# A change to a kernel

A Trainium2 kernel in raw Bass. Each change is traced through the code before it is run; then its result is given, and at the end why.

## The inputs

From the reference program:

~~~python
kernel_name = 'mk_recurrent_d2_jaxref_r8_9a9610'
~~~

The reference program's inputs, by name, type and shape:

~~~text
L0_attn_x: float32 [8, 512, 128]
L0_attn_W_dq: float32 [64, 128]
L0_attn_W_uq: float32 [128, 64]
L0_attn_W_dkv: float32 [64, 128]
L0_attn_W_uk: float32 [128, 64]
L0_attn_W_uv: float32 [128, 64]
L0_attn_W_o: float32 [128, 128]
L0_ffn_w1: float32 [8, 128, 64]
L0_ffn_b1: float32 [8, 64]
L0_ffn_w2: float32 [8, 64, 128]
L0_ffn_b2: float32 [8, 128]
L0_ffn_centroids: float32 [8, 128]
L0_ffn_w_route: float32 [8, 128]
L1_attn_Wk: float32 [64, 128]
L1_attn_bk: float32 [64]
L1_attn_Wv: float32 [128, 128]
L1_attn_bv: float32 [128]
L1_attn_Wq: float32 [64, 128]
L1_attn_bq: float32 [64]
L1_attn_gamma: float32 [128]
L1_attn_beta: float32 [128]
L1_ffn_weight: float32 [128, 128]
~~~

## The kernel

This version passes the check below. Parts that the changes do not touch are left out, as marked.

~~~python
from contextlib import ExitStack
import concourse.bass as bass
from concourse import mybir
ALU = mybir.AluOpType
ACT = mybir.ActivationFunctionType
F32 = mybir.dt.float32
BF16 = mybir.dt.bfloat16
AX_X = mybir.AxisListType.X
P = 128
HEADS, HD = 16, 8
EXPERTS, HID = 8, 64
DS = 64
VK = 128 + DS
# ... lines 14 to 16 left out
NEG = -1e30
PARTS = 3
QUAD = 32
STACK_DMAS, WRITE_DMAS = 4, 6
PAIRS = PARTS * PARTS * HD
MAXROW = 96
# ... lines 23 to 25 left out
FILLS, FH, FW = 2, 8, 16
# ... lines 27 to 31 left out
A_PIECES = ("xnt", "q", "k", "logits", "gt", "m_rows0", "h0", "h1", "h2", "h3", "v", "gb0", "gb1", "gb2", "gb3", "m_rows1", "out")
# ... lines 33 to 35 left out
PLAN = {
# ... lines 37 to 47 left out
LAST_PLAN = {
# ... lines 49 to 58 left out
    (5, 9): ["prev:c_y2", "last:lev_d2"], (6, 0): ["prev:c_r3", "last:lev_a3"], (6, 1): ["prev:c_u3", "last:lev_d3", "last:lev_a4"],
    (6, 2): ["prev:c_y3", "last:lev_d4"], (6, 3): ["prev:c_out", "last:lev_a5"], (6, 4): ["last:lev_d5"], (6, 5): ["last:lev_a6"],
    (6, 6): ["last:lev_d6"], (6, 7): ["last:c_u0"], (6, 8): ["last:c_y0"], (6, 9): ["last:c_r1"], (7, 0): ["last:c_u1", "last:c_y1"],
# ... lines 62 to 70 stand in the diff
PLAN_CURRENT = ("gb0", "gb1", "gb2", "gb3", "out", "pv0", "pv1", "pv2", "yt", "x1", "m_rows1", "zero_state")
SEQUENCES = 8
class SecondLayer:
# ... lines 74 to 84 left out
        self.rhs, self.u_sb, self.state = squares
        self.stats, self.mv, self.vare, self.rstd = small
        self.ps_c0, self.ps_c1 = banks
class Seq:
    def __init__(self, c):
        self.c, self.parity = c, c % 2
# ... lines 91 to 94 left out
def iteration(second, nxt, cur, prev, older, plan=PLAN):
    for step in range(1 + max(at[0] for at in plan)):
        for u in range(UNITS):
# ... lines 98 to 103 stand in the diff
                if of is not None:
                    yield name, (of, step) if name in ("pv0", "pv1") else (of, step - 1) if name in ("pv2", "yt") else (of,)
def schedule():
# ... lines 107 to 113 stand in the diff
    yield from iteration(None, *seqs[:SEQUENCES - 5:-1])
    yield from iteration(None, None, *seqs[:SEQUENCES - 4:-1], plan=LAST_PLAN)
def numbers(pieces, last_apart=False):
# ... lines 117 to 123 left out
A_NUMBER = numbers(A_PIECES)
# ... lines 125 to 128 left out
def two_layers(nc, x_in, W_dq, W_uq, W_dkv, W_uk, W_uv, W_o, w1_in, b1_in, w2_in, b2_in, cent_in, route_in,
               Wk_in, bk_in, Wv_in, bv_in, Wq_in, bq_in, gamma_in, beta_in, sign_in, out):
    SEQS, TOK, D = x_in.shape
    NT = TOK // P
    QL = W_dq.shape[0]
    KVL = W_dkv.shape[0]
    NC = EXPERTS * HID // P
    assert D == P and NT == 4 and SEQS == SEQUENCES and NC == 4
    with ExitStack() as ctx:
# ... lines 138 to 143 left out
        ps_s = psum("ps_s", [P, 2, 512])
        ps_e = psum("ps_e", [P, 2, 512])
        ps_v = psum("ps_v", [P, 512])
        ps_a = psum("ps_a", [P, 512])
        ps_c0 = psum("ps_c0", [P, 512])
        ps_c1 = psum("ps_c1", [P, 512])
        ident = sb("ident", [P, P])
        identb = sb("identb", [P, P], BF16)
        negmask = sb("negmask", [P, P], BF16)
# ... lines 153 to 160 left out
        nat = {n: sb("nat_" + n, s) for n, s in (
            ("dq", [QL, P]), ("uq", [P, QL]), ("dkv", [KVL, P]), ("uk", [P, KVL]), ("uv", [P, KVL]), ("o", [P, P]),
            ("wk", [DS, P]), ("wv", [P, P]), ("wq", [DS, P]), ("sg", [P, P]), ("cent", [EXPERTS, P]))}
        uqT = sb("uqT", [QL, P])
        oT = sb("oT", [P, P])
        wqeT = sb("wqeT", [P, P])
        keffT = sb("keffT", [KVL, P])
        veff = sb("veff", [KVL, P])
        w_q = sb("w_q", [P, P])
        w_k = sb("w_k", [P, P])
        w_v = sb("w_v", [P, P])
        rw = sb("rw", [2 * EXPERTS, P])
        rwT = sb("rwT", [P, 2 * EXPERTS])
        cent_ss = sb("cent_ss", [EXPERTS, 1])
        cent_sq = sb("cent_sq", [EXPERTS, P])
        cent_rn = sb("cent_rn", [EXPERTS, 2])
        w1s = sb("w1s", [P, EXPERTS, HID])
        vecs = sb("vecs", [NC + 4, P])
        vecT = sb("vecT", [P, NC + 4])
# ... lines 180 to 184 left out
        wkT = sb("wkT", [P, P])
        wqT = sb("wqT", [P, P])
        wvk = sb("wvk", [P, VK])
# ... lines 188 to 190 left out
        vkbias = sb("vkbias", [P, VK])
# ... lines 192 to 202 left out
        xnT = [sb(f"xnT{p}", [P, TOK]) for p in range(2)]
# ... lines 204 to 206 left out
        parts = [sb(n, [P, PARTS, TOK], BF16) for n in ("qparts", "kparts")]
        rest = [xn[:, :, :].rearrange("p i d -> p (i d)"), sb("krest", [P, TOK])[:, :]]
# ... lines 209 to 219 left out
        gparts = sb("gparts", [P, NT, PARTS, QUAD], BF16)
        gT = sb("gT", [MAXROW, TOK], BF16)
        hid = sb("hid", [P, NC, TOK])
        tG = sb("tG", [P, TOK])
        cand = sb("cand", [P, NT, HEADS, 3])
        nm = sb("nm", [P, NT, HALF_HEADS])
        nmrest = sb("nmrest", [P, NT, HALF_HEADS])
        mparts = sb("mparts", [P, NT, PARTS, 32], BF16)
# ... lines 228 to 235 left out
        body = SecondLayer([tile3(sb(f"second{n}", [P, TOK])[:, :]) for n in range(SecondLayer.TILES3)],
# ... lines 237 to 242 left out
        last = SecondLayer([t.rearrange("p a (x d) -> p (a x) d", d=P) for t in done[:SecondLayer.TILES3]],
                           [t.rearrange("p a c -> p (a c)") for t in done[SecondLayer.TILES3:SecondLayer.TILES3 + SecondLayer.TILES2]],
                           parts[0][:, :, :].rearrange("p r q -> p (r q)").bitcast(F32).rearrange("p (i d) -> p i d", i=NT),
                           [rest[1][:, P * n:P * n + P] for n in range(3)], small, (ps_s[:, 0, :], ps_s[:, 1, :]))
        max_scratch = nc.dram_tensor("max_scratch", (PARTS * 32, TOK), BF16).ap()
# ... lines 248 to 254 stand in the diff
        stats0 stats1 stats2 mv0 mv1 mv2 var0 var1 var2 rstd0 rstd1 rstd2 norm0 norm1 norm2
        ss_ready ssm_ready rn_ready hi_ready mid_ready parts_ready
# ... lines 257 to 261 left out
        S = {n: sem(n) for n in names}
        second_names = """c0_filled c0_emptied c1_filled c1_emptied stats1 stats2 mv1 mv2 var1 var2 rstd1 rstd2 norm1 norm2
        diag_ready dtmp_ready inv1_ready invt_ready pair_ready blocks_ready tf_ready syg_ready out_ready stored""".split()
        body.S = S
        last.S = {n: sem("last_" + n) for n in second_names}
# ... lines 267 to 273 left out
        def bcast(ap, axis, n):
            ap = ap.unsqueeze(axis)
            shape = list(ap.shape)
            shape[axis] = n
            return ap.to_broadcast(shape)
        def run(pieces):
            for name, at in schedule():
                if name in pieces:
                    pieces[name](*at)
        x_view = x_in.rearrange("b (i p) d -> b p i d", p=P)
# ... lines 284 to 309 stand in the diff
            sp.wait_ge(S["ones_ready"], 1)
            for p in range(2):
                sp.dma_start(kst[p][PAIRS:SROWS, :, :], bcast(ones_bf[:, :], 1, HEADS)).then_inc(S["ones_loaded"], 16)
            def dram(view, b):
                return view[b.c]
            def load_residual(b):
                after(sp, S["x1_ready"], b.count(1, 0))
                sp.dma_start(x_res[:, :, :], dram(x_view, b)).then_inc(S["res_loaded"], 16)
            def load_x(b):
                if b.c == 0:
                    return
                sp.wait_ge(S["parts_ready"], b.count(2, -1))
                sp.dma_start(xn[:, :, :], dram(x_view, b)).then_inc(S["x_loaded"], 16)
            def write_parts(b, n):
                after(sp, S[f"stack_loaded1_{b.parity}"], 16 * STACK_DMAS * (b.c // 2))
                for r, ready in enumerate(("hi_ready", "mid_ready", "parts_ready")):
                    sp.wait_ge(S[ready], b.count(2, n + 1))
                    to = (q_scratch[b.parity][:, r], k_scratch[b.parity][r])[n]
                    sp.dma_start(to.rearrange("d h q -> h d q"), parts[n][:, r, :]).then_inc(S["scratch_written"], 16)
            def load_stacks(b, half):
                heads = slice(HALF_HEADS * half, HALF_HEADS * (half + 1))
                span = slice(HALF_HEADS * TOK * half, HALF_HEADS * TOK * (half + 1))
                loaded = S[f"stack_loaded{half}_{b.parity}"]
                after(sp, S["e_filled"], b.count(GROUPS * UNITS, GROUPS * UNITS * (half - 3) // 2))
                sp.wait_ge(S["scratch_written"], 16 * b.count(WRITE_DMAS, WRITE_DMAS))
# ... lines 335 to 349 left out
            def c_out(b):
                r, o = second_layer(b)
                sp.wait_ge(r.S["out_ready"], o.count(1, 1))
                sp.dma_start(dram(out_view, b), r.out_sb[:, :, :]).then_inc(r.S["stored"], 16)
# ... lines 354 to 356 left out
            sp.wait_ge(body.S["stored"], 16 * (SEQS - 1))
            sp.wait_ge(last.S["stored"], 16)
        @block.gpsimd
        def _(pool):
            g = nc.gpsimd
            steps = [0]
            def chain(ins):
                steps[0] += 1
                ins.then_inc(S["mask_step"], 1)
                pool.wait_ge(S["mask_step"], steps[0])
            chain(g.memset(b2f[:, :], 0.0))
            chain(g.memset(vecs[:, :], 0.0))
            chain(g.memset(vkrow[:, :], 0.0))
            g.memset(halfpow[:, :], -0.5).then_inc(S["small_zeroed"], 1)
            chain(g.memset(ident[:, :], 0.0))
# ... lines 372 to 390 stand in the diff
                g.tensor_tensor(cent_rn[:, 1:2], cent_rn[:, 0:1], halfpow[0:EXPERTS, 0:1], ALU.pow).then_inc(S["cent_rn_ready"], 1)
            def masks():
                chain(g.memset(vaug[:, :, :, :], 0.0))
                for odd in range(FILLS):
                    chain(g.memset(vaug[:, :, odd:HEADS:FILLS, FW * odd + HD:FW * odd + HD + 1], 1.0))
                chain(g.memset(pick[:, :, :], 0.0))
                for r in range(PARTS):
                    chain(g.affine_select(out=pick[:, :, :].rearrange("p c (a f) -> p c a f", a=2),
# ... lines 399 to 404 stand in the diff
                full = body.hn
                low = full[:, 0, :].rearrange("p (n a) -> p n a", a=2)[:, :, 0]
                chain(g.memset(full[:, :, :], 0.0))
                chain(g.memset(low, 1.0))
                chain(g.affine_select(out=low, in_=low, compare_op=ALU.is_equal, fill=0.0, base=-1,
                                      pattern=[[-2, P // 2]], channel_multiplier=1))
# ... lines 411 to 415 left out
                for lv in range(1, IN_SQUARE + 1):
# ... lines 417 to 420 left out
                    chain(g.affine_select(out=second, in_=second, compare_op=ALU.is_ge, fill=0.0, base=0,
                                          pattern=[[-2 * w, nb], [0, w]], channel_multiplier=1))
                    chain(g.affine_select(out=second, in_=second, compare_op=ALU.is_ge, fill=0.0, base=w - 1,
                                          pattern=[[2 * w, nb], [0, w]], channel_multiplier=-1))
# ... lines 425 to 429 left out
                pool.sem_inc(S["masks_ready"], 1)
            def ln_rstd(n, b):
                r, o = second_layer(b) if n else (body, b)
                pool.wait_ge(r.S[f"mv{n}"], o.count(NT, NT))
# ... lines 434 to 442 stand in the diff
                g.tensor_tensor(parts[n][:, 2, :], rest[n], parts[n][:, 1, :], ALU.subtract).then_inc(S["parts_ready"], 1)
            def token_norms(b):
# ... lines 445 to 449 left out
            def gates(b):
# ... lines 451 to 453 left out
                g.tensor_copy(rows(0), bcast(gate[:, :, :], 2, PARTS)).then_inc(S["ghi_ready"], 1)
                pool.wait_ge(S["ghi_ready"], b.count(1, 1))
                g.tensor_tensor(grest[:, :, :], gate[:, :, :], gparts[:, :, 0, 0:EXPERTS], ALU.subtract).then_inc(S["grest_ready"], 1)
                pool.wait_ge(S["grest_ready"], b.count(1, 1))
                g.tensor_copy(rows(1), bcast(grest[:, :, :], 2, PARTS)).then_inc(S["gmid_ready"], 1)
                pool.wait_ge(S["gmid_ready"], b.count(1, 1))
                g.tensor_tensor(rows(2), bcast(grest[:, :, :], 2, PARTS), rows(1), ALU.subtract).then_inc(S["gparts_ready"], 1)
            def m_parts(b, half):
                H = HALF_HEADS
                pool.wait_ge(S["nm_ready"], b.count(2, half + 1))
                if half:
                    pool.wait_ge(S["a_filled"], A_NUMBER[b.c, "m_rows0"] + 1)
                elif b.c > 0:
                    pool.wait_ge(S["a_filled"], A_NUMBER[b.c - 1, "m_rows1"] + 1)
# ... lines 468 to 482 left out
            def c_gram(b):
                r, o = second_layer(b)
                pool.wait_ge(r.S["diag_ready"], o.count(P // SQ, P // SQ))
                g.tensor_tensor(r.a_sq, r.diag, bcast(low_sq[:, :], 1, NT), ALU.mult).then_inc(r.S["dtmp_ready"], 1)
                pool.wait_ge(r.S["dtmp_ready"], o.count(1, 1))
                g.tensor_tensor(r.inv_sq, bcast(eye_sq[:, :], 1, NT), r.a_sq, ALU.subtract).then_inc(r.S["inv1_ready"], 1)
                g.tensor_tensor(r.pair_up[:, 0, :, :], r.diag, bcast(up_sq[:, 0, :], 1, NT), ALU.mult).then_inc(r.S["pair_ready"], 1)
# ... lines 490 to 492 left out
            def c_out(b):
# ... lines 494 to 499 left out
                g.tensor_tensor(r.out_sb[:, :, :], x1[b.parity][:, :, :], r.syg[:, :, :], ALU.add).then_inc(r.S["out_ready"], 1)
            def zero_state(b):
                pool.wait_ge(S["e_filled"], b.count(GROUPS * UNITS, 0))
                g.memset(last.state, 0.0)
                g.memset(last.invT, 0.0)
                g.memset(last.inv_lo, 0.0).then_inc(last.S["blocks_ready"], 1)
# ... lines 506 to 550 stand in the diff
                r, o = second_layer(b)
                after(pe, r.S["c0_emptied"], C0_NUMBER[b.c, n])
            def c1_fill(b, n):
# ... lines 554 to 557 left out
            def xnt(b):
                a_fill(b, "xnt")
                pe.wait_ge(S["norm0"], b.count(NT, NT))
# ... lines 561 to 571 stand in the diff
            def logits(b):
                a_fill(b, "logits")
                for i in range(NT):
                    last = mm(ps_a[:, 16 * i:16 * i + 16], xnT[b.parity][:, tok(i)], rwT[:, :], start=True, stop=True)
                last.then_inc(S["a_filled"], 1)
            def gt(b):
                a_fill(b, "gt")
                pe.wait_ge(S["gparts_ready"], b.count(1, 1))
                for i in range(NT):
                    last = tr(ps_a[:, :].bitcast(BF16)[0:MAXROW, tok(i)],
                              gparts[:, i, :, :].rearrange("p r e -> p (r e)"), identb[:, :])
                last.then_inc(S["a_filled"], 1)
            def h(b, c):
# ... lines 585 to 590 stand in the diff
            def out_piece(b):
                a_fill(b, "out")
                pe.wait_ge(S["b2_ready"], PARTS)
                for i in range(NT):
                    for c in range(NC):
                        mm(ps_a[:, tok(i)], hid[:, c, tok(i)], w2s[:, c, :], start=(i == 0 and c == 0), stop=False,
                           skip_group_check=True)
                    last = mm(ps_a[:, tok(i)], gT[:, tok(i)], b2s[:, :], start=False, stop=True, skip_group_check=True)
                last.then_inc(S["a_filled"], 1)
            def m_rows(b, half):
                a_fill(b, f"m_rows{half}")
                pe.wait_ge(S["mparts_ready"], b.count(2, half + 1))
                for i in range(NT):
                    last = tr(ps_a[:, :].bitcast(BF16)[0:PARTS * 32, tok(i)],
                              mparts[:, i, :, :].rearrange("p r h -> p (r h)"), identb[:, :])
                last.then_inc(S["a_filled"], 1)
            def unit(cur, nxt, grp, u):
                if nxt is not None:
# ... lines 609 to 614 stand in the diff
                after(pe, S["e_emptied"], b.count(GROUPS * UNITS, UNITS * grp + u - 1))
                if grp % 2 == 0 and u == 0:
                    pe.wait_ge(S["mrow_loaded"], b.count(32, 8 * grp + 16))
# ... lines 618 to 630 left out
            def s_unit(b, grp, u):
                q, k = qst[b.parity], kst[b.parity]
                bank = u % 2
                after(pe, S["s_emptied"], b.count(GROUPS * UNITS, UNITS * grp + u - 1))
                if grp % 2 == 0 and u == 0:
                    pe.wait_ge(S[f"stack_loaded{grp // 2}_{b.parity}"], 16 * STACK_DMAS * (b.c // 2 + 1))
# ... lines 637 to 718 left out
            def lev_a(b, lv):
# ... lines 720 to 729 left out
                else:
                    pe.wait_ge(r.S["blocks_ready"], blocks_moved(b))
                    for i in range(NT):
                        last = mm(r.ps_c0[H:P, H * i:H * i + H], r.gram[0:H, i, H:P], r.inv_lo[0:H, i, :], start=True, stop=True,
                                  skip_group_check=True)
# ... lines 735 to 738 left out
            def lev_d(b, lv):
# ... lines 740 to 752 left out
                else:
                    for i in range(NT):
                        last = mm(r.ps_c1[0:H, H * i:H * i + H], r.a_hi[H:P, i, :], r.invT[H:P, i, H:P], start=True, stop=True,
                                  skip_group_check=True)
# ... lines 757 to 775 left out
            def c_y(b, c):
# ... lines 777 to 785 left out
                else:
                    mm(r.ps_c0[:, 0:P], r.vk[:, c, VK - P:VK], r.u_sb[:, :], start=True, stop=True).then_inc(r.S["c0_filled"], 1)
            pieces = {"xnt": xnt, "q": lambda b: qk(b, 0), "k": lambda b: qk(b, 1), "v": v, "logits": logits, "gt": gt,
# ... lines 789 to 793 left out
            for lv in range(1, LEVELS):
                pieces[f"lev_a{lv}"] = lambda b, lv=lv: lev_a(b, lv)
                pieces[f"lev_d{lv}"] = lambda b, lv=lv: lev_d(b, lv)
            for c in range(NT):
# ... lines 798 to 840 stand in the diff
                r, o = second_layer(b)
                act.wait_ge(r.S["c0_filled"], C0_NUMBER[b.c, n] + 1)
# ... lines 843 to 845 left out
            def xnt(b):
                a_full(b, "xnt")
                copy(xnT[b.parity][:, :], ps_a[:, :]).then_inc(S["a_emptied"], 1)
                after(act, S["rn_ready"], b.count(1, 0))
                for i in range(NT):
                    af(tG[:, i * P:(i + 1) * P], xn[:, i, :], ACT.Square, accum_out=ss[:, i:i + 1]).then_inc(S["ss_ready"], 1)
# ... lines 852 to 860 stand in the diff
                copy(vaug[:, :, 1:HEADS:FILLS, FW:FW + HD], by_turn[:, :, :, 1, :]).then_inc(S["a_emptied"], 1)
            def gates(b):
                act.wait_ge(S["dlt_ready"], b.count(1, 1))
                af(ex[:, :, :], dlt[:, :, :], ACT.Exp).then_inc(S["ex_ready"], 1)
            def gt(b):
                a_full(b, "gt")
                copy(gT[:, :], ps_a[:, :].bitcast(BF16)[0:MAXROW, 0:TOK]).then_inc(S["a_emptied"], 1)
            def h(b, c):
                a_full(b, f"h{c}")
                after(act, S["gelu_ready"], b.count(1, 0))
                af(hid[:, c, :], ps_a[:, :], ACT.Identity, bias=vecT[:, c:c + 1]).then_inc(S["a_emptied"], 1)
            def gelu(b):
                act.wait_ge(S["a_emptied"], A_NUMBER[b.c, "h3"] + 1)
                af(hid[:, :, :], hid[:, :, :], ACT.Gelu).then_inc(S["gelu_ready"], 1)
            def out_piece(b):
                a_full(b, "out")
                af(tG[:, :], ps_a[:, :], ACT.Tanh).then_inc(S["tg_ready"], 1)
            def m_rows(b, half):
                a_full(b, f"m_rows{half}")
                after(act, S["mscratch_written"], b.count(32, 16 * half))
                copy(mrow[:, :], ps_a[:, :].bitcast(BF16)[0:PARTS * 32, 0:TOK]).then_inc(S["a_emptied"], 1)
            def unit(cur, nxt, grp, u):
# ... lines 883 to 924 left out
            def lev_d(b):
                r, o = second_layer(b)
                act.wait_ge(r.S["invt_ready"], o.count(IN_SQUARE + 2, IN_SQUARE + 1))
                for n in range(P // SQ):
                    sq = slice(SQ * n, SQ * n + SQ)
                    copy(r.invT[sq, :, sq], r.invT_sq[sq, :, :]).then_inc(r.S["blocks_ready"], 1)
            def c_ffn(b):
# ... lines 932 to 934 left out
                af(r.tF[:, :], r.ps_c1[:, :], ACT.Tanh).then_inc(r.S["tf_ready"], 1)
            def c_u(b, c):
                r, o = second_layer(b)
                c0_full(b, f"c_u{c}")
                copy(r.u_sb[:, :], r.ps_c0[:, 0:P]).then_inc(r.S["c0_emptied"], 1)
            pieces = {"xnt": xnt, "q": lambda b: split_hi(b, 0), "k": lambda b: split_hi(b, 1), "v": v, "gates": gates, "gt": gt,
                      "gelu": gelu, "out": out_piece, "m_rows0": lambda b: m_rows(b, 0), "m_rows1": lambda b: m_rows(b, 1), "pv2": pv, "c_xn2t": c_xn2t, "c_ht": c_ht, "c_kt": c_kt,
                      "c_qt": c_qt, "c_gram": c_gram, "c_ffn": c_ffn}
            for c in range(NC):
                pieces[f"h{c}"] = lambda b, c=c: h(b, c)
                pieces[f"c_u{c}"] = lambda b, c=c: c_u(b, c)
# ... lines 946 to 952 stand in the diff
            def prepare():
                dve.wait_ge(S["loaded"], LOADED)
# ... lines 955 to 959 left out
                vec.tensor_tensor(b2r[:, 1, :], b2r[:, 0, :], b2p[:, 0, :], ALU.subtract).then_inc(S["prep_out2"], 1)
# ... lines 961 to 963 left out
                vec.tensor_tensor(b2p[:, 2, :], b2r[:, 1, :], b2p[:, 1, :], ALU.subtract).then_inc(S["prep_out2"], 1)
                dve.wait_ge(S["prep_out2"], 6)
# ... lines 966 to 974 stand in the diff
                r, o = second_layer(b)
                dve.wait_ge(r.S["c0_filled"], C0_NUMBER[b.c, n] + 1)
# ... lines 977 to 979 left out
            def ln_stats(n, b):
                r, o = second_layer(b) if n else (body, b)
                if n == 0:
                    dve.wait_ge(S["x_loaded"], o.count(16, 16))
                    src = xn
                elif n == 1:
                    dve.wait_ge(S["x1_ready"], b.count(1, 1))
                    src = x1[b.parity]
                else:
                    dve.wait_ge(r.S["norm1"], o.count(NT, NT))
                    src = r.xn2
                for i in range(NT):
                    vec.bn_stats(r.stats[n][:, i, :], src[:, i, :]).then_inc(r.S[f"stats{n}"], 1)
# ... lines 993 to 995 left out
            def ln_norm(n, b):
                r, o = second_layer(b) if n else (body, b)
                src, dst = ((xn, xn), (x1[b.parity], r.xn2), (r.xn2, r.hn))[n]
# ... lines 999 to 1005 left out
                for i in range(NT):
                    vec.tensor_scalar(dst[:, i, :], src[:, i, :], r.mv[n][:, i, 0:1], r.rstd[n][:, i:i + 1], ALU.subtract, ALU.mult)\
                        .then_inc(r.S[f"norm{n}"], 1)
# ... lines 1009 to 1015 stand in the diff
                lg = ps_a[:, 0:2 * EXPERTS * NT].rearrange("p (i e) -> p i e", i=NT)
                vec.tensor_tensor(coss[:, :, :], lg[:, :, 0:EXPERTS], bcast(rn[:, :], 2, EXPERTS), ALU.mult).then_inc(S["cos_ready"], 1)
                dve.wait_ge(S["cos_ready"], b.count(1, 1))
                vec.tensor_tensor(logit[:, :, :], lg[:, :, EXPERTS:2 * EXPERTS], coss[:, :, :], ALU.add).then_inc(S["a_emptied"], 1)
                dve.wait_ge(S["a_emptied"], A_NUMBER[b.c, "logits"] + 1)
                for i in range(NT):
                    vec.max(top8[:, i, :], logit[:, i, :]).then_inc(S["top_ready"], 1)
            def gates(b):
# ... lines 1024 to 1036 left out
                vec.tensor_tensor(gate[:, :, :], gm[:, :, :], bcast(grec[:, :], 2, EXPERTS), ALU.mult).then_inc(S["gate_ready"], 1)
# ... lines 1038 to 1040 left out
                vec.tensor_tensor(hid[:, c, :], hid[:, c, :], ps_a[:, :], ALU.mult).then_inc(S["a_emptied"], 1)
# ... lines 1042 to 1046 left out
            def unit(cur, nxt, mgrp, u):
# ... lines 1048 to 1053 left out
                h0 = head_of(mgrp, hds[0])
# ... lines 1055 to 1066 left out
            def yt(b, grp):
                fill = grp // FILLS
# ... lines 1069 to 1099 left out
            def lev_d(b, lv):
                r, o = second_layer(b)
                H = P // 2
                def bank(t, rows, width):
# ... lines 1104 to 1136 left out
            def c_y(b, c):
                r, o = second_layer(b)
                if c == 0:
                    c0_full(b, f"c_y{c}")
                    vec.tensor_copy(r.state[DS:P, :], r.ps_c0[DS:P, 0:P]).then_inc(r.S["c0_emptied"], 1)
                elif c < NT - 1:
                    c0_full(b, f"c_y{c}")
                    vec.tensor_tensor(r.state[DS:P, :], r.state[DS:P, :], r.ps_c0[DS:P, 0:P], ALU.add).then_inc(r.S["c0_emptied"], 1)
# ... lines 1145 to 1149 left out
            pieces = {"ln1_stats": lambda b: ln_stats(0, b), "ln2_stats": lambda b: ln_stats(1, b), "ln3_stats": lambda b: ln_stats(2, b),
# ... lines 1151 to 1153 left out
            for c in range(NC):
                pieces[f"gb{c}"] = lambda b, c=c: gb(b, c)
                pieces[f"c_r{c}"] = lambda b, c=c: c_r(b, c)
                pieces[f"c_y{c}"] = lambda b, c=c: c_y(b, c)
            for lv in range(1, LEVELS):
# ... lines 1159 to 1165 stand in the diff
S_SLOT = [0, 0, 0, 0, 1, 1, 1, 1, 1, 2]
_INS = ["L0_attn_x", "L0_attn_W_dq", "L0_attn_W_uq", "L0_attn_W_dkv", "L0_attn_W_uk", "L0_attn_W_uv", "L0_attn_W_o",
# ... lines 1168 to 1187 left out
~~~

## The check

Each version is built for the chip and then run in the instruction-level simulator with its race detector on. The run must end, and the outputs must be finite and agree with the reference within bounds. A version can fail by a data race, a semaphore race, a deadlock, NaN or inf, wrong values, a read of memory that it has not written, or a refusal by the build. The simulator fills memory that was never written with NaN and refuses most reads of bytes that still belong to an earlier tile.

## Change 1, to the kernel above

~~~diff
--- before.py
+++ after.py
@@ -62,9 +62,12 @@
     (7, 1): ["last:c_r2"], (7, 2): ["last:c_u2"], (7, 3): ["last:c_y2"], (7, 4): ["last:c_r3"], (7, 5): ["last:c_u3"],
     (7, 6): ["last:c_y3"], (7, 7): ["last:c_out"],
 }
-HEAD = [(name, 0) for name in ("ln1_stats", "ln1_rstd", "ln1_norm", "xnt", "q", "k", "rn_first")] + [
-    ("prepare", None), ("load_x", 1), ("stacks0", 0), ("stacks1", 0)] + [
-    (name, 1) for name in ("ln1_stats", "ln1_rstd", "ln1_norm", "xnt", "q", "k", "stacks0", "stacks1")] + [("masks", None)]
+HEAD = [("weights", None), ("ln1_stats", 0), ("ln1_rstd", 0), ("constants", None), ("ln1_norm", 0), ("xnt", 0), ("q", 0), ("k", 0),
+        ("rn_first", 0), ("load_x", 1), ("stacks0", 0), ("stacks1", 0), ("prepare", None), ("logits", 0), ("ln1_stats", 1), ("ln1_rstd", 1),
+        ("h0", 0), ("ln1_norm", 1), ("xnt", 1), ("gates", 0), ("q", 1), ("h1", 0), ("k", 1), ("stacks0", 1), ("stacks1", 1), ("h2", 0),
+        ("h3", 0), ("gt", 0), ("gelu", 0), ("masks", None), ("busy", None)]
+FIRST_PLAN = {(2, 0): ["m_parts0"], (2, 4): ["m_rows0"], (2, 5): ["masks2"], (3, 2): ["v"], (4, 0): ["m_parts1"]}
+PLAN_COMMON = ("masks2",)
 PLAN_SECOND = ("load_x", "ln1_stats", "ln1_rstd", "ln1_norm", "xnt", "q", "k", "stacks0", "stacks1")
 PLAN_NEXT = ("rn", "logits", "gates", "gt", "h0", "h1", "h2", "h3", "gelu", "v", "m_parts0", "m_rows0", "m_parts1")
 PLAN_OLDER = ("c_y2", "c_r3", "c_u3", "c_y3", "c_out")
@@ -98,6 +101,9 @@
             if step < GROUPS:
                 yield "unit", (cur, nxt, step, u)
             for name in plan.get((step, u), []):
+                if name in PLAN_COMMON:
+                    yield name, ()
+                    continue
                 of = second if name in PLAN_SECOND else nxt if name in PLAN_NEXT else \
                     cur if name in PLAN_CURRENT or name.startswith("last:") else older if name in PLAN_OLDER else prev
                 name = name.removeprefix("last:").removeprefix("prev:")
@@ -107,7 +113,7 @@
     seqs = [Seq(c) for c in range(SEQUENCES)]
     for name, c in HEAD:
         yield name, () if c is None else (seqs[c],)
-    yield from iteration(None, seqs[0], None, None, None)
+    yield from iteration(None, seqs[0], None, None, None, plan=FIRST_PLAN)
     yield "settle", ()
     for t in range(2, SEQUENCES):
         yield from iteration(*(seqs[t - behind] if t >= behind else None for behind in range(5)))
@@ -248,7 +254,7 @@
         q_scratch = nc.dram_tensor("q_scratch", (2, HD, PARTS, HEADS, TOK), BF16).ap()
         k_scratch = nc.dram_tensor("k_scratch", (2, PARTS, HD, HEADS, TOK), BF16).ap()
         names = """const_ready mask_step loaded ones_ready ones_loaded prep_pe prep_out prep_out2 prep_sign small_zeroed b2_ready
-        first_loaded cent_ss_ready cent_rn_ready masks_ready
+        q_loaded k_loaded cent_ss_ready cent_rn_ready masks_ready
         x_loaded res_loaded scratch_written stack_loaded0_0 stack_loaded1_0 stack_loaded0_1 stack_loaded1_1 mscratch_written mrow_loaded stored
         a_filled a_emptied c0_filled c0_emptied c1_filled c1_emptied pv_used yt_filled v_emptied v_ready
         s_filled s_emptied e_filled e_emptied
@@ -284,26 +290,26 @@
         out_view = out.rearrange("b (i p) d -> b p i d", p=P)
         def row(v):
             return v.rearrange("(o d) -> o d", o=1)
-        first_loads = [
-            (nat["uq"][:, :], W_uq), (nat["o"][:, :], W_o), (nat["dq"][:, :], W_dq), (nat["dkv"][:, :], W_dkv), (nat["uk"][:, :], W_uk),
-            (nat["uv"][:, :], W_uv), (nat["cent"][:, :], cent_in)]
+        q_loads = [(nat["uq"][:, :], W_uq), (nat["dq"][:, :], W_dq)]
+        k_loads = [(nat["uk"][:, :], W_uk), (nat["dkv"][:, :], W_dkv)]
         loads = [
-            (rw[EXPERTS:2 * EXPERTS, :], route_in), (w1s[:, :, :], w1_in.rearrange("e d f -> d e f")),
+            (nat["cent"][:, :], cent_in), (rw[EXPERTS:2 * EXPERTS, :], route_in), (nat["o"][:, :], W_o), (nat["uv"][:, :], W_uv),
+            (w1s[:, :, :], w1_in.rearrange("e d f -> d e f")),
             (w2s[:, :, :], w2_in.rearrange("(c a) f d -> (a f) c d", a=2)),
-            (nat["wk"][:, :], Wk_in), (nat["wv"][:, :], Wv_in), (nat["wq"][:, :], Wq_in), (nat["sg"][:, :], sign_in)]
+            (nat["wk"][:, :], Wk_in), (nat["wq"][:, :], Wq_in), (nat["wv"][:, :], Wv_in), (nat["sg"][:, :], sign_in)]
         zero_loads = [(b2f[QUAD * r + EXPERTS * n:QUAD * r + EXPERTS * (n + 1), :], b2_in) for r in range(PARTS) for n in range(PARTS)] + [
             (vecs[0:NC, :], b1_in.rearrange("(c a) f -> c (a f)", a=2)), (vecs[NC:NC + 1, :], row(gamma_in)),
             (vecs[NC + 1:NC + 2, :], row(beta_in)), (vecs[NC + 2:NC + 3, DS:P], row(bk_in)), (vecs[NC + 3:NC + 4, DS:P], row(bq_in)),
             (vkrow[:, 0:P], row(bv_in)), (vkrow[:, P:P + DS], row(bk_in))]
-        FIRST_LOADED = 16 * len(first_loads)
+        Q_LOADED, K_LOADED = 16 * len(q_loads), 16 * len(k_loads)
         LOADED = 16 * (len(loads) + len(zero_loads))
         @block.sync
         def _(sp):
             sp.dma_start(xn[:, :, :], x_view[0]).then_inc(S["x_loaded"], 16)
-            for dst, src in first_loads:
-                sp.dma_start(dst, src).then_inc(S["first_loaded"], 16)
-            for dst, src in loads:
-                sp.dma_start(dst, src).then_inc(S["loaded"], 16)
+            for dst, src in q_loads:
+                sp.dma_start(dst, src).then_inc(S["q_loaded"], 16)
+            for dst, src in k_loads:
+                sp.dma_start(dst, src).then_inc(S["k_loaded"], 16)
             sp.wait_ge(S["small_zeroed"], 1)
             for dst, src in zero_loads:
                 sp.dma_start(dst, src).then_inc(S["loaded"], 16)
@@ -372,19 +378,20 @@
             chain(g.affine_select(out=ident[:, :], in_=ident[:, :], compare_op=ALU.not_equal, fill=1.0, base=0,
                                   pattern=[[-1, P]], channel_multiplier=1))
             chain(g.tensor_copy(identb[:, :], ident[:, :]))
+            g.memset(body.state, 0.0).then_inc(S["const_ready"], 1)
             chain(g.memset(ones_row[:, :], 1.0))
             g.memset(ones_bf[:, :], 1.0).then_inc(S["ones_ready"], 1)
-            g.memset(body.state, 0.0).then_inc(S["const_ready"], 1)
-            chain(g.memset(negmask[:, :], 0.0))
-            chain(g.affine_select(out=negmask[:, :], in_=negmask[:, :], compare_op=ALU.is_ge, fill=NEG, base=0,
-                                  pattern=[[-1, P]], channel_multiplier=1))
-            for n, t in enumerate((wkT[:, 0:DS], wqT[:, 0:DS])):
-                g.memset(t, 0.0).then_inc(S["const_ready"], 1)
-                pool.wait_ge(S["const_ready"], n + 2)
-            chain(g.memset(cand[:, :, :, :], -3e38))
-            chain(g.memset(mparts[:, :, :, :], 0.0))
-            chain(g.memset(gparts[:, :, :, :], 0.0))
-            g.memset(gT[:, :], 0.0).then_inc(S["const_ready"], 1)
+            def constants():
+                chain(g.memset(negmask[:, :], 0.0))
+                chain(g.affine_select(out=negmask[:, :], in_=negmask[:, :], compare_op=ALU.is_ge, fill=NEG, base=0,
+                                      pattern=[[-1, P]], channel_multiplier=1))
+                for n, t in enumerate((wkT[:, 0:DS], wqT[:, 0:DS])):
+                    g.memset(t, 0.0).then_inc(S["const_ready"], 1)
+                    pool.wait_ge(S["const_ready"], n + 2)
+                chain(g.memset(cand[:, :, :, :], -3e38))
+                chain(g.memset(mparts[:, :, :, :], 0.0))
+                chain(g.memset(gparts[:, :, :, :], 0.0))
+                g.memset(gT[:, :], 0.0).then_inc(S["const_ready"], 1)
             def centroids():
                 pool.wait_ge(S["cent_ss_ready"], 1)
                 chain(g.tensor_scalar(cent_rn[:, 0:1], cent_ss[:, :], NORM_EPS * NORM_EPS, None, ALU.max))
@@ -399,6 +406,8 @@
                                           in_=pick[:, :, :].rearrange("p c (a f) -> p c a f", a=2),
                                           compare_op=ALU.not_equal, fill=1.0, base=-EXPERTS * r,
                                           pattern=[[-2, NC], [-1, 2], [0, HID]], channel_multiplier=1))
+                pool.sem_inc(S["masks_ready"], 1)
+            def masks2():
                 chain(g.memset(strict[:, :], 1.0))
                 chain(g.affine_select(out=strict[:, :], in_=strict[:, :], compare_op=ALU.is_gt, fill=0.0, base=0,
                                       pattern=[[1, P]], channel_multiplier=-1))
@@ -434,9 +443,9 @@
                 g.tensor_scalar(r.vare[n][:, :], r.mv[n][:, :, 1], LN_EPS, None, ALU.add).then_inc(r.S[f"var{n}"], 1)
                 pool.wait_ge(r.S[f"var{n}"], o.count(1, 1))
                 g.tensor_tensor(r.rstd[n][:, :], r.vare[n][:, :], halfpow[:, :], ALU.pow).then_inc(r.S[f"rstd{n}"], 1)
-                if n == 0 and b.c == 0:
-                    centroids()
             def split_rest(n, b):
+                if b.c == 0 and n == 1:
+                    return
                 pool.wait_ge(S["a_emptied"], A_NUMBER[b.c, ("q", "k")[n]] + 1)
                 g.tensor_copy(parts[n][:, 1, :], rest[n]).then_inc(S["mid_ready"], 1)
                 pool.wait_ge(S["mid_ready"], b.count(2, n + 1))
@@ -506,45 +515,60 @@
             run({"ln1_rstd": lambda b: ln_rstd(0, b), "ln2_norm": lambda b: ln_rstd(1, b), "ln3_norm": lambda b: ln_rstd(2, b),
                        "q": lambda b: split_rest(0, b), "k": lambda b: split_rest(1, b), "rn_first": token_norms, "rn": lambda b: token_norms(b) if b.c > 0 else None, "gates": gates,
                        "m_parts0": lambda b: m_parts(b, 0), "m_parts1": lambda b: m_parts(b, 1), "x1": x1_piece, "c_gram": c_gram, "c_out": c_out,
-                       "zero_state": zero_state, "masks": masks})
+                       "zero_state": zero_state, "masks": masks, "masks2": masks2, "constants": constants,
+                       "prepare": centroids})
         @block.tensor
         def _(pe):
             mm, tr = nc.tensor.matmul, nc.tensor.transpose
             pe.wait_ge(S["const_ready"], 1)
-            pe.wait_ge(S["first_loaded"], FIRST_LOADED)
             done = [0]
             def prep(ins):
                 done[0] += 1
                 ins.then_inc(S["prep_pe"], 1)
             def ready(n):
                 pe.wait_ge(S["prep_out"], n)
-            prep(tr(ps_a[0:QL, 0:P], nat["uq"][:, :], ident[:, :]))
-            prep(tr(ps_c0[:, 0:P], nat["o"][:, :], ident[:, :]))
-            ready(2)
-            prep(mm(ps_c1[:, 0:P], uqT[:, :], nat["dq"][:, :], start=True, stop=True))
-            prep(mm(ps_a[:, 0:P], nat["dq"][:, :], uqT[:, :], start=True, stop=True))
-            prep(mm(ps_c0[0:KVL, 0:P], nat["uv"][:, :], oT[:, :], start=True, stop=True))
-            ready(5)
-            prep(mm(ps_c1[0:KVL, 0:P], nat["uk"][:, :], wqeT[:, :], start=True, stop=True))
-            prep(mm(ps_c0[:, 0:P], nat["dkv"][:, :], veff[:, :], start=True, stop=True))
-            ready(7)
-            prep(mm(ps_a[:, 0:P], nat["dkv"][:, :], keffT[:, :], start=True, stop=True))
-            ready(8)
+            def keep_busy(n):
+                for _ in range(n):
+                    mm(ps_e[:, 1, :].rearrange("p (a c) -> p a c", c=P), identb[:, :], bcast(identb[:, :], 1, 4), start=True, stop=True,
+                       skip_group_check=True)
+            def weights():
+                keep_busy(3)
+                pe.wait_ge(S["q_loaded"], Q_LOADED)
+                prep(tr(ps_s[0:QL, 0, 0:P], nat["uq"][:, :], ident[:, :]))
+                keep_busy(1)
+                ready(1)
+                prep(mm(ps_s[:, 1, 0:P], uqT[:, :], nat["dq"][:, :], start=True, stop=True))
+                prep(mm(ps_e[:, 0, 0:P], nat["dq"][:, :], uqT[:, :], start=True, stop=True))
+                keep_busy(1)
+                ready(2)
+                pe.wait_ge(S["k_loaded"], K_LOADED)
+                prep(mm(ps_c0[0:KVL, 0:P], nat["uk"][:, :], wqeT[:, :], start=True, stop=True))
+                keep_busy(2)
+                ready(4)
+                prep(mm(ps_c1[:, 0:P], nat["dkv"][:, :], keffT[:, :], start=True, stop=True))
+                keep_busy(2)
+                ready(5)
             def prepare():
                 pe.wait_ge(S["const_ready"], 4)
                 pe.wait_ge(S["loaded"], LOADED)
-                pe.wait_ge(S["ones_loaded"], 32)
                 prep(tr(ps_c0[:, 0:DS], nat["wk"][:, :], ident[0:DS, 0:DS]))
+                prep(tr(ps_c0[:, P:2 * P], nat["o"][:, :], ident[:, :]))
                 prep(tr(ps_c1[:, 0:DS], nat["wq"][:, :], ident[0:DS, 0:DS]))
-                prep(tr(ps_v[:, 0:NC + 4], vecs[:, :], ident[0:NC + 4, 0:NC + 4]))
+                prep(tr(ps_c1[:, P:P + NC + 4], vecs[:, :], ident[0:NC + 4, 0:NC + 4]))
                 prep(tr(ps_s[:, 0, 0:P], nat["wv"][:, :], ident[:, :]))
                 prep(tr(ps_s[:, 1, 0:P], nat["sg"][:, :], ident[:, :]))
                 prep(mm(ps_e[:, 0, 0:VK], ones_row[:, :], vkrow[:, :], start=True, stop=True))
-                ready(17)
-                prep(tr(ps_e[:, 1, 0:2 * EXPERTS], rw[:, :], ident[0:2 * EXPERTS, 0:2 * EXPERTS]))
+                keep_busy(4)
+                ready(PREP_RW)
+                prep(tr(ps_s[:, 0, 0:2 * EXPERTS], rw[:, :], ident[0:2 * EXPERTS, 0:2 * EXPERTS]))
+                prep(mm(ps_s[0:KVL, 1, 0:P], nat["uv"][:, :], oT[:, :], start=True, stop=True))
+                keep_busy(3)
+                ready(PREP_OUT - 1)
+                prep(mm(ps_e[:, 0, 0:P], nat["dkv"][:, :], veff[:, :], start=True, stop=True))
+            def settle():
+                pe.wait_ge(S["masks_ready"], 2)
+                pe.wait_ge(S["ones_loaded"], 32)
                 ready(PREP_OUT)
-            def settle():
-                pe.wait_ge(S["masks_ready"], 1)
             def a_fill(b, n):
                 after(pe, S["a_emptied"], A_NUMBER[b.c, n])
             def c0_fill(b, n):
@@ -561,11 +585,19 @@
                 for i in range(NT):
                     last = tr(ps_a[:, tok(i)], xn[:, i, :], ident[:, :])
                 last.then_inc(S["a_filled"], 1)
+                if b.c < 2:
+                    keep_busy(2)
             def qk(b, n):
-                a_fill(b, ("q", "k")[n])
-                mm(ps_a[:, :], (w_q, w_k)[n][:, :], xnT[b.parity][:, :], start=True, stop=True).then_inc(S["a_filled"], 1)
+                bank = ps_a
+                if b.c == 0 and n == 1:
+                    bank = ps_v
+                else:
+                    a_fill(b, ("q", "k")[n])
+                mm(bank[:, :], (w_q, w_k)[n][:, :], xnT[b.parity][:, :], start=True, stop=True).then_inc(S["a_filled"], 1)
             def v(b):
                 a_fill(b, "v")
+                if b.c == 0:
+                    ready(PREP_OUT)
                 for i in range(NT):
                     last = mm(ps_a[:, tok(i)], xnT[b.parity][:, tok(i)], w_v[:, :], start=True, stop=True)
                 last.then_inc(S["a_filled"], 1)
@@ -585,6 +617,8 @@
                 a_fill(b, f"h{c}")
                 mm(ps_a[:, :], w1s[:, 2 * c:2 * c + 2, :].rearrange("p e f -> p (e f)"), xnT[b.parity][:, :], start=True, stop=True)\
                     .then_inc(S["a_filled"], 1)
+                if b.c == 0:
+                    keep_busy(2)
             def gb(b, c):
                 a_fill(b, f"gb{c}")
                 mm(ps_a[:, :], pick[:, c, :], gT[:, :], start=True, stop=True).then_inc(S["a_filled"], 1)
@@ -609,6 +643,8 @@
                     s_unit(nxt, grp, u)
                 if cur is not None:
                     e_unit(cur, grp, u)
+                else:
+                    keep_busy(1)
             def e_unit(b, grp, u):
                 q, k = qst[b.parity], kst[b.parity]
                 bank = u % 2
@@ -798,43 +834,45 @@
                 pieces[f"c_r{c}"] = lambda b, c=c: c_r(b, c)
                 pieces[f"c_u{c}"] = lambda b, c=c: c_u(b, c)
                 pieces[f"c_y{c}"] = lambda b, c=c: c_y(b, c)
-            run(pieces | {"unit": unit, "prepare": prepare, "settle": settle})
+            run(pieces | {"unit": unit, "weights": weights, "prepare": prepare, "settle": settle, "busy": lambda: keep_busy(8)})
         @block.scalar
         def _(act):
             af = nc.scalar.activation
             copy = nc.scalar.copy
             sqrt_hd = float(HD) ** 0.5
-            act.wait_ge(S["first_loaded"], FIRST_LOADED)
-            af(cent_sq[:, :], nat["cent"][:, :], ACT.Square, accum_out=cent_ss[:, :]).then_inc(S["cent_ss_ready"], 1)
+            for dst, src in loads:
+                act.dma_start(dst, src).then_inc(S["loaded"], 16)
             def prep(n, dst, src, scale=None):
                 act.wait_ge(S["prep_pe"], n)
                 (copy(dst, src) if scale is None else nc.scalar.mul(dst, src, scale)).then_inc(S["prep_out"], 1)
-            prep(1, uqT[:, :], ps_a[0:QL, 0:P])
-            prep(2, oT[:, :], ps_c0[:, 0:P])
-            prep(3, wqeT[:, :], ps_c1[:, 0:P])
-            prep(4, w_q[:, :], ps_a[:, 0:P], 1.0 / sqrt_hd)
-            prep(5, veff[:, :], ps_c0[0:KVL, 0:P])
-            prep(6, keffT[:, :], ps_c1[0:KVL, 0:P])
-            prep(7, w_v[:, :], ps_c0[:, 0:P])
-            prep(8, w_k[:, :], ps_a[:, 0:P])
+            def weights():
+                prep(1, uqT[:, :], ps_s[0:QL, 0, 0:P])
+                prep(2, wqeT[:, :], ps_s[:, 1, 0:P])
+                prep(3, w_q[:, :], ps_e[:, 0, 0:P], 1.0 / sqrt_hd)
+                prep(4, keffT[:, :], ps_c0[0:KVL, 0:P])
+                prep(5, w_k[:, :], ps_c1[:, 0:P])
             def prepare():
                 act.wait_ge(S["loaded"], LOADED)
                 act.wait_ge(S["const_ready"], 4)
-                prep(9, wkT[:, DS:P], ps_c0[:, 0:DS])
-                prep(9, wvk[:, P:P + DS], ps_c0[:, 0:DS])
-                prep(10, wqT[:, DS:P], ps_c1[:, 0:DS])
-                prep(11, vecT[:, :], ps_v[:, 0:NC + 4])
-                act.wait_ge(S["prep_out"], 12)
+                af(cent_sq[:, :], nat["cent"][:, :], ACT.Square, accum_out=cent_ss[:, :]).then_inc(S["cent_ss_ready"], 1)
+                prep(7, wkT[:, DS:P], ps_c0[:, 0:DS])
+                prep(7, wvk[:, P:P + DS], ps_c0[:, 0:DS])
+                prep(9, wqT[:, DS:P], ps_c1[:, 0:DS])
+                prep(9, vecT[:, :], ps_c1[:, P:P + NC + 4])
+                act.wait_ge(S["prep_out"], 9)
                 nc.scalar.mul(bq_lr[:, :], vecT[:, NC + 3:NC + 4], LR).then_inc(S["prep_out"], 1)
-                prep(12, wvk[:, 0:P], ps_s[:, 0, 0:P])
-                act.wait_ge(S["prep_pe"], 13)
+                prep(10, wvk[:, 0:P], ps_s[:, 0, 0:P])
+                act.wait_ge(S["prep_pe"], 11)
                 af(sgT[:, :], ps_s[:, 1, 0:P], ACT.Sign).then_inc(S["prep_sign"], 1)
                 act.wait_ge(S["prep_sign"], 1)
                 nc.scalar.mul(sgT[:, :], sgT[:, :], 0.5).then_inc(S["prep_out"], 1)
-                prep(14, vkbias[:, :], ps_e[:, 0, 0:VK])
+                prep(7, oT[:, :], ps_c0[:, P:2 * P])
                 act.wait_ge(S["cent_rn_ready"], 1)
                 nc.scalar.mul(rw[0:EXPERTS, :], nat["cent"][:, :], cent_rn[:, 1:2]).then_inc(S["prep_out"], 1)
-                prep(15, rwT[:, :], ps_e[:, 1, 0:2 * EXPERTS])
+                prep(12, vkbias[:, :], ps_e[:, 0, 0:VK])
+                prep(13, rwT[:, :], ps_s[:, 0, 0:2 * EXPERTS])
+                prep(14, veff[:, :], ps_s[0:KVL, 1, 0:P])
+                prep(15, w_v[:, :], ps_e[:, 0, 0:P])
             def a_full(b, n):
                 act.wait_ge(S["a_filled"], A_NUMBER[b.c, n] + 1)
             def c0_full(b, n):
@@ -852,9 +890,11 @@
             def split_hi(b, n):
                 a_full(b, ("q", "k")[n])
                 after(act, S["scratch_written"], 16 * b.count(WRITE_DMAS, 0))
-                copy(parts[n][:, 0, :], ps_a[:, :]).then_inc(S["hi_ready"], 1)
+                copy(parts[n][:, 0, :], (ps_v if b.c == 0 and n == 1 else ps_a)[:, :]).then_inc(S["hi_ready"], 1)
             def v(b):
                 a_full(b, "v")
+                if b.c == 0:
+                    act.wait_ge(S["masks_ready"], 1)
                 after(act, S["pv_used"], b.count(3 * GROUPS, 0))
                 by_turn = ps_a[:, :].rearrange("p (i h t d) -> p i h t d", i=NT, t=FILLS, d=HD)
                 copy(vaug[:, :, 0:HEADS:FILLS, 0:HD], by_turn[:, :, :, 0, :]).then_inc(S["v_ready"], 1)
@@ -946,7 +986,7 @@
             for lv in range(1, LEVELS):
                 pieces[f"lev_a{lv}"] = lambda b, lv=lv: lev_a(b, lv)
             pieces[f"lev_d{IN_SQUARE}"] = lev_d
-            run(pieces | {"unit": unit, "prepare": prepare})
+            run(pieces | {"unit": unit, "weights": weights, "prepare": prepare})
         @block.vector
         def _(dve):
             vec = nc.vector
@@ -966,9 +1006,9 @@
                 for r in range(PARTS):
                     vec.tensor_copy(b2s[QUAD * r:QUAD * (r + 1), :], b2p[QUAD * r:QUAD * (r + 1), r, :]).then_inc(S["b2_ready"], 1)
                 dve.wait_ge(S["const_ready"], 4)
+            def settle():
+                dve.wait_ge(S["masks_ready"], 2)
                 dve.wait_ge(S["prep_out"], PREP_OUT)
-            def settle():
-                dve.wait_ge(S["masks_ready"], 1)
             def a_full(b, n):
                 dve.wait_ge(S["a_filled"], A_NUMBER[b.c, n] + 1)
             def c0_full(b, n):
@@ -1009,7 +1049,15 @@
             def split_rest(b, n):
                 dve.wait_ge(S["hi_ready"], b.count(2, n + 1))
                 after(dve, S["parts_ready"], b.count(2, 0))
-                vec.tensor_tensor(rest[n], ps_a[:, :], parts[n][:, 0, :], ALU.subtract).then_inc(S["a_emptied"], 1)
+                bank = ps_v if b.c == 0 and n == 1 else ps_a
+                vec.tensor_tensor(rest[n], bank[:, :], parts[n][:, 0, :], ALU.subtract).then_inc(S["a_emptied"], 1)
+                if b.c == 0 and n == 1:
+                    dve.wait_ge(S["a_emptied"], A_NUMBER[0, "k"] + 1)
+                    dve.wait_ge(S["mid_ready"], 1)
+                    vec.tensor_copy(parts[1][:, 1, :], rest[1]).then_inc(S["mid_ready"], 1)
+                    dve.wait_ge(S["mid_ready"], 2)
+                    dve.wait_ge(S["parts_ready"], 1)
+                    vec.tensor_tensor(parts[1][:, 2, :], rest[1], parts[1][:, 1, :], ALU.subtract).then_inc(S["parts_ready"], 1)
             def logits(b):
                 a_full(b, "logits")
                 dve.wait_ge(S["rn_ready"], b.count(1, 1))
@@ -1159,7 +1207,7 @@
                 pieces[f"lev_d{lv}"] = lambda b, lv=lv: lev_d(b, lv)
                 pieces[f"lev_a{lv}"] = lambda b, lv=lv: lev_a(b, lv)
             run(pieces | {"unit": unit, "prepare": prepare, "settle": settle})
-PREP_OUT = 18
+PREP_OUT, PREP_RW = 18, 14
 S_UNIT = [(i, (P * i, P * i + P), (0, 1, 2, 3)) for i in range(4)] + [
     (1, (0, 128), (0, 1, 2, 3)), (2, (0, 256), (0, 1)), (2, (0, 256), (2, 3)),
     (3, (0, 256), (0, 1)), (3, (0, 256), (2, 3)), (3, (256, 384), (0, 1, 2, 3))]
~~~

### Trace

1. Hunks in order.
 - HEAD is reordered, with new pieces `weights`, `constants` and `busy`. `FIRST_PLAN` and `PLAN_COMMON` are new, and the first iteration uses `FIRST_PLAN`.
 - Semaphore `first_loaded` becomes `q_loaded` and `k_loaded`.
 - The `loads` DMAs move to the ACT queue.
 - Pool: `const_ready` step 1 comes earlier, `constants()` and `masks2()` are split off, centroids move to `prepare`, and k of sequence 0 is skipped in `split_rest`.
 - PE: prep is rebuilt over ps_s, ps_e, ps_c0 and ps_c1. `keep_busy` writes ps_e bank 1, and k of sequence 0 uses ps_v.
 - ACT: prep is renumbered, and `v` waits for `masks_ready`.
 - DVE: the `PREP_OUT` wait moves to settle, and DVE does the k split of sequence 0. `PREP_RW` is 14.

2. Loads. `q_loads` and `k_loads` hold two DMAs each, so both targets are 32. `LOADED` is computed from the lists, and both queues increment `loaded`. Can a partial count satisfy a wait? Every printed wait uses the full total, so no. The ACT-queue destinations (`nat`, `rw[8:16]`, `w1s`, `w2s`) have no printed memset before them. The zero loads still follow `small_zeroed`.

3. `weights`, run by hand. PE waits `const_ready >= 1`. That increment comes from `body.state`, behind the chained `ident` and `identb`, so `keep_busy` reads written bf16.
 - uq goes to ps_s bank 0 (prep_pe 1), and ACT writes uqT (prep_out 1).
 - `ready(1)`, then ps_s bank 1 (2) and ps_e bank 0 (3). ACT writes wqeT (2) and w_q (3).
 - `ready(2)` and `k_loaded`, then ps_c0 (4), and ACT writes keffT (4).
 - `ready(4)`, then ps_c1 (5), and ACT writes w_k (5); `ready(5)` follows.
 The `keep_busy` output is 4 x 128 fp32, exactly one bank, and it is never ps_e bank 0.

4. PE `prepare`. wk goes to ps_c0 (6), o to ps_c0 (7), wq to ps_c1 (8), vecs to ps_c1 (9), wv to ps_s bank 0 (10), sg to ps_s bank 1 (11), vkrow to ps_e bank 0 (12). Does ACT read ps_c0 or ps_c1 while PE writes a neighbouring column of the same bank? The Trainium skill's PSUM page calls that a collision. ACT waits 7 for the ps_c0 reads and 9 for both ps_c1 reads, so the second write has landed.

5. ACT counts in `prepare`: wkT 6, wvk 7, wqT 8, vecT 9, bq_lr 10, wvk 11, sgT 12, oT 13, rw 14, vkbias 15, rwT 16, veff 17, w_v 18. `ready(PREP_RW)` is 14: rw is written, ps_s bank 0 is drained (11), the sign has read bank 1 (by 12), and oT is ready (13). Then rw gives 13 and uv gives 14. `ready(17)` covers veff and the vkbias read of ps_e bank 0, so the last matmul (15) may overwrite it. The total is 18, equal to `PREP_OUT`.

6. Could the missing `ready(18)` at the end of PE `prepare` hurt? `logits` needs rwT (16) and h needs w1s. s_unit reuses ps_s, whose last reads are 16 and 17. w_v is read in `v`, which has `ready(PREP_OUT)` for `b.c == 0`. ps_e bank 0 is next written by e_unit, after settle, which has the same wait.

7. k of sequence 0 in ps_v. A numbers are xnt 0, q 1, k 2. PE skips `a_fill` for k but has passed q's, so xnT is copied. `a_filled` becomes 3. ACT waits 3 and copies from ps_v; DVE waits `hi_ready` 2, subtracts, and brings `a_emptied` to 3. `logits` then waits for 3, which orders every later ps_v write after both reads.

8. mid/parts. Can DVE's increment meet Pool's wait for `mid_ready >= 1`? DVE first waits `mid_ready >= 1`, so its increment is the second. It likewise waits `parts_ready >= 1` before making it 2. SP waits 1 for q and 2 for k, still in buffer order. DVE has waited `a_emptied >= 3` before reading rest[1]. For sequence 1, `after(dve, S["parts_ready"], 2)` stands before DVE's `split_rest` rewrites rest, and ACT waits 96 on `scratch_written` before new parts. Pool's sequence 1 split follows DVE through `a_emptied`.

9. Ring of waits in HEAD. Pool runs rstd 0, constants, q 0, norms, centroids, rstd 1, gates 0, q 1, k 1, masks. ACT `prepare` needs const 4, produced before q 0. Centroids need `cent_ss_ready`, which ACT issues before waiting on `cent_rn_ready`. DVE stats 1 need x_loaded 32, and SP's `load_x` waits only parts 1. ACT gates follow xnt 1, which needs rstd 1, earlier on Pool. PE gt needs gparts, from Pool gates after DVE gates, and DVE gates precede q 1. No cycle appears.

10. First iteration. The steps are 0 to 4, so all group units run provided GROUPS is 4, which the `grp // 2` stack indexing fits. Every PLAN_NEXT name occurs for sequence 0 in HEAD or `FIRST_PLAN` (`rn` is `rn_first`). m_rows0 at (2,4) needs m_parts0 at (2,0), which needs nm of the first half, from groups 0 and 1. The DVE lines that raise `nm_ready` are left out.

11. Masks. `masks` writes vaug and pick and increments once; `masks2` makes it 2. ACT `v` waits 1 before overwriting vaug. PE and DVE wait 2 in settle, before the second layer. `masks2` uses `body.hn` as scratch, before any second-layer piece. negmask, cand, gT, mparts and gparts come from `constants`, and PE, ACT and DVE wait const 4 in `prepare`. ones_row is read after that wait too.

12. `ones_loaded` moves to settle, yet s_unit runs before it. Does s_unit read rows PAIRS:SROWS of kst? Those rows pair with the mrow load, and of the two e_unit alone waits `mrow_loaded`; of the loads, s_unit waits only for the stacks. The s_unit matmul lines are left out, but the score pass cannot use rows whose partner is not loaded yet.

13. `keep_busy` in units runs only when `cur` is None. That is the first iteration alone, as the final one has cur = sequence 7. Nobody reads ps_e bank 1 then, and the later e_unit is on the same PE queue. ACT reads vecT as the h bias after its own wait for prep_out 9. The DVE wait removed from `prepare` guarded prep results that no printed DVE head piece reads.

14. Forecast. The riskiest new access is the k product of sequence 0 in ps_v with parts written by DVE; `dve.wait_ge(S["mid_ready"], 1)` and the `logits` wait on `a_emptied` close it. The remaining doubt is in left-out lines (the s_unit rows and the place of `nm_ready`). No fault follows from the printed ones, so a pass is expected.

Verdict before the run: it passes the check (chance of passing: 82 in 100).

### Result

The version passed the check. It also gave the right result on a Trainium2 chip.

## Why change 1 passed

A near version failed with a data race:

~~~text
PsumBankConflict: PSUM bank conflict (core 0): Activation READ(ps_c0) and the earlier PE WRITE(ps_c0) both use PSUM bank 6, partitions 0-31, and nothing orders them: the earlier instruction is PE instruction #28 and engine Activation is only synchronized with PE instructions through #23.
Prior Instruction I-1109 :  PE Matmult out=[dt.float32@ps_c0_set+128:[[512, 128], [1, 128]]] in=[dt.float32@ident_set:[[128, 128], [1, 128]], dt.float32@nat_o_set:[[128, 128], [1, 128]]] start_tensor_calc=True stop_tensor_calc=True is_transpose=True tile_size=(128, 128) tile_position=(0, 0)  update:S[prep_pe]++1
[cut]
~~~

From that version to this one:

~~~diff
--- before.py
+++ after.py
@@ -553,17 +553,17 @@
                 pe.wait_ge(S["loaded"], LOADED)
                 prep(tr(ps_c0[:, 0:DS], nat["wk"][:, :], ident[0:DS, 0:DS]))
+                prep(tr(ps_c0[:, P:2 * P], nat["o"][:, :], ident[:, :]))
                 prep(tr(ps_c1[:, 0:DS], nat["wq"][:, :], ident[0:DS, 0:DS]))
                 prep(tr(ps_c1[:, P:P + NC + 4], vecs[:, :], ident[0:NC + 4, 0:NC + 4]))
                 prep(tr(ps_s[:, 0, 0:P], nat["wv"][:, :], ident[:, :]))
                 prep(tr(ps_s[:, 1, 0:P], nat["sg"][:, :], ident[:, :]))
-                prep(tr(ps_c0[:, P:2 * P], nat["o"][:, :], ident[:, :]))
                 prep(mm(ps_e[:, 0, 0:VK], ones_row[:, :], vkrow[:, :], start=True, stop=True))
                 keep_busy(4)
                 ready(PREP_RW)
-                prep(tr(ps_c0[:, 2 * P:2 * P + 2 * EXPERTS], rw[:, :], ident[0:2 * EXPERTS, 0:2 * EXPERTS]))
-                prep(mm(ps_c1[0:KVL, 2 * P:3 * P], nat["uv"][:, :], oT[:, :], start=True, stop=True))
+                prep(tr(ps_s[:, 0, 0:2 * EXPERTS], rw[:, :], ident[0:2 * EXPERTS, 0:2 * EXPERTS]))
+                prep(mm(ps_s[0:KVL, 1, 0:P], nat["uv"][:, :], oT[:, :], start=True, stop=True))
                 keep_busy(3)
                 ready(PREP_OUT - 1)
-                prep(mm(ps_c1[:, 3 * P:4 * P], nat["dkv"][:, :], veff[:, :], start=True, stop=True))
+                prep(mm(ps_e[:, 0, 0:P], nat["dkv"][:, :], veff[:, :], start=True, stop=True))
             def settle():
                 pe.wait_ge(S["masks_ready"], 2)
@@ -856,22 +856,22 @@
                 act.wait_ge(S["const_ready"], 4)
                 af(cent_sq[:, :], nat["cent"][:, :], ACT.Square, accum_out=cent_ss[:, :]).then_inc(S["cent_ss_ready"], 1)
-                prep(6, wkT[:, DS:P], ps_c0[:, 0:DS])
-                prep(6, wvk[:, P:P + DS], ps_c0[:, 0:DS])
-                prep(7, wqT[:, DS:P], ps_c1[:, 0:DS])
-                prep(8, vecT[:, :], ps_c1[:, P:P + NC + 4])
+                prep(7, wkT[:, DS:P], ps_c0[:, 0:DS])
+                prep(7, wvk[:, P:P + DS], ps_c0[:, 0:DS])
+                prep(9, wqT[:, DS:P], ps_c1[:, 0:DS])
+                prep(9, vecT[:, :], ps_c1[:, P:P + NC + 4])
                 act.wait_ge(S["prep_out"], 9)
                 nc.scalar.mul(bq_lr[:, :], vecT[:, NC + 3:NC + 4], LR).then_inc(S["prep_out"], 1)
-                prep(9, wvk[:, 0:P], ps_s[:, 0, 0:P])
-                act.wait_ge(S["prep_pe"], 10)
+                prep(10, wvk[:, 0:P], ps_s[:, 0, 0:P])
+                act.wait_ge(S["prep_pe"], 11)
                 af(sgT[:, :], ps_s[:, 1, 0:P], ACT.Sign).then_inc(S["prep_sign"], 1)
                 act.wait_ge(S["prep_sign"], 1)
                 nc.scalar.mul(sgT[:, :], sgT[:, :], 0.5).then_inc(S["prep_out"], 1)
-                prep(11, oT[:, :], ps_c0[:, P:2 * P])
+                prep(7, oT[:, :], ps_c0[:, P:2 * P])
                 act.wait_ge(S["cent_rn_ready"], 1)
                 nc.scalar.mul(rw[0:EXPERTS, :], nat["cent"][:, :], cent_rn[:, 1:2]).then_inc(S["prep_out"], 1)
                 prep(12, vkbias[:, :], ps_e[:, 0, 0:VK])
-                prep(13, rwT[:, :], ps_c0[:, 2 * P:2 * P + 2 * EXPERTS])
-                prep(14, veff[:, :], ps_c1[0:KVL, 2 * P:3 * P])
-                prep(15, w_v[:, :], ps_c1[:, 3 * P:4 * P])
+                prep(13, rwT[:, :], ps_s[:, 0, 0:2 * EXPERTS])
+                prep(14, veff[:, :], ps_s[0:KVL, 1, 0:P])
+                prep(15, w_v[:, :], ps_e[:, 0, 0:P])
             def a_full(b, n):
                 act.wait_ge(S["a_filled"], A_NUMBER[b.c, n] + 1)
~~~

The easiest place to break is PE `prepare`, where two transposes share ps_c0 (`wk` in columns from 0, `o` in columns from P) and two share ps_c1. ACT drains both banks while PE is still issuing. The PSUM page of the Trainium skill gives the rule: TensorE and ScalarE may not access the same bank and quadrant at once, even at disjoint columns.

The passing code issues `o` directly after `wk` (prep_pe 6 and 7), then `wq` and `vecs` (8 and 9). ACT reads ps_c0 only after `prep(7, ...)` and ps_c1 only after `prep(9, ...)`. The later products use ps_s and ps_e bank 0, behind `ready(PREP_RW)` and `ready(PREP_OUT - 1)`. At 14, the ps_s reads are done; at 17, so is the vkbias read.

The near version issued `o` as the eleventh prep, while `prep(6, wkT...)` and `prep(6, wvk...)` waited only for the sixth. The message agrees: PE #28 writes `ps_c0_set+128` from `nat_o_set`, and Activation is synchronized only through #23. Counting `wk`, `wq`, `vecs`, `wv`, `sg`, `o` puts `wk` at #23 and `o` at #28. The message does not name the ACT instruction; likely it is one of those two reads.

The trace in hindsight. The forecast was right. Step 4 decided it: it asked whether ACT reads ps_c0 or ps_c1 while PE writes neighbouring columns, and closed it with the waits for 7 and 9. Step 5 recounts correctly to 18 and closes the reuse of ps_s and ps_e. Step 14 ranked the ps_v access as riskiest, while the near run broke in the banks of step 4. Step 12 rested on a guess about the s_unit matmul lines and step 10 on the left-out place of `nm_ready`. The passing simulator run shows neither fails there, and the chip run gave the right result, which does not prove every ordering.

To carry over. When setup matmuls are reordered or packed into shared PSUM banks, check that each reader's wait covers every write PE may issue to that bank before the read ends, not only the write whose columns it reads.
